# A change to a kernel

A Trainium2 kernel in Tile for eight cores. Each change is traced through the code before it is run; then its result is given, and at the end why.

## The reference

~~~python
import numpy as np
import jax
import jax.numpy as jnp
def _softmax(x, axis=-1):
    return jax.nn.softmax(x, axis=axis)
def _gelu(x):
    return jax.nn.gelu(x, approximate=True)
def _silu(x):
    return jax.nn.silu(x)
def _sigmoid(x):
    return jax.nn.sigmoid(x)
def _layernorm(x, axis=-1, eps=1e-05):
    m = jnp.mean(x, axis=axis, keepdims=True)
    v = jnp.var(x, axis=axis, keepdims=True)
    return (x - m) / jnp.sqrt(v + eps)
def _scatter_add(tgt, idx, src, axis=0):
    return tgt.at[idx].add(src)
def _segment_sum(src, seg, n):
    return jax.ops.segment_sum(src, seg, n)
kernel_name = 'mk_prb_d1_jaxref_r8_ab6775'
def setup_float32(seed: int=0):
    np.random.seed(seed)
    _w = jnp.asarray
    def _L0_attn_setup():
        import jax, jax.numpy as jnp
        import numpy as np
        NUM_HEADS = 16
        PAD_ID = 0.0
        key = jax.random.key(0)
        ks = jax.random.split(key, 9)
        B, T, C = (2, 256, 128)
        x = jax.random.normal(ks[0], (B, T, C), dtype=jnp.float32)
        lim = (6.0 / (C + C)) ** 0.5
        def w(k):
            return jax.random.uniform(k, (C, C), dtype=jnp.float32, minval=-lim, maxval=lim)
        def b(k):
            return jax.random.uniform(k, (C,), dtype=jnp.float32)
        return {'x': x, 'wq_w': w(ks[1]), 'wq_b': b(ks[2]), 'wk_w': w(ks[3]), 'wk_b': b(ks[4]), 'wv_w': w(ks[5]), 'wv_b': b(ks[6]), 'wo_w': w(ks[7]), 'wo_b': b(ks[8])}
    _L0_attn_in = _L0_attn_setup()
    def _L0_ffn_setup():
        import jax, jax.numpy as jnp
        import numpy as np
        N_EXP = 8
        TOP_K = 2
        CAPACITY_FACTOR = 1.25
        key = jax.random.key(0)
        ks = jax.random.split(key, 5)
        B, T, D = (4, 128, 128)
        H = 4 * D
        E = N_EXP
        x = jax.random.normal(ks[0], (B, T, D), jnp.float32)
        gate_w = jax.random.normal(ks[1], (D, E), jnp.float32) * 0.02
        c_fc = jax.random.normal(ks[2], (E, D, H), jnp.float32) * 0.02
        fc_bias = jnp.zeros((E, 1, H), jnp.float32)
        c_proj = jax.random.normal(ks[3], (E, H, D), jnp.float32) * 0.02
        proj_bias = jnp.zeros((E, 1, D), jnp.float32)
        return dict(x=x, gate_w=gate_w, c_fc=c_fc, fc_bias=fc_bias, c_proj=c_proj, proj_bias=proj_bias)
    _L0_ffn_in = _L0_ffn_setup()
    _d = {'L0_attn_x': _L0_attn_in['x'], 'L0_attn_wq_w': _L0_attn_in['wq_w'], 'L0_attn_wq_b': _L0_attn_in['wq_b'], 'L0_attn_wk_w': _L0_attn_in['wk_w'], 'L0_attn_wk_b': _L0_attn_in['wk_b'], 'L0_attn_wv_w': _L0_attn_in['wv_w'], 'L0_attn_wv_b': _L0_attn_in['wv_b'], 'L0_attn_wo_w': _L0_attn_in['wo_w'], 'L0_attn_wo_b': _L0_attn_in['wo_b'], 'L0_ffn_gate_w': _L0_ffn_in['gate_w'], 'L0_ffn_c_fc': _L0_ffn_in['c_fc'], 'L0_ffn_fc_bias': _L0_ffn_in['fc_bias'], 'L0_ffn_c_proj': _L0_ffn_in['c_proj'], 'L0_ffn_proj_bias': _L0_ffn_in['proj_bias']}
    _x0 = _d['L0_attn_x']
    _d['L0_attn_x'] = jax.random.normal(jax.random.fold_in(jax.random.key(0), 1), (8, 512, 128), dtype=_x0.dtype)
    del _x0
    return _d
def reference_float32(L0_attn_x, L0_attn_wq_w, L0_attn_wq_b, L0_attn_wk_w, L0_attn_wk_b, L0_attn_wv_w, L0_attn_wv_b, L0_attn_wo_w, L0_attn_wo_b, L0_ffn_gate_w, L0_ffn_c_fc, L0_ffn_fc_bias, L0_ffn_c_proj, L0_ffn_proj_bias):
    def _L0_attn_ref(x, wq_w, wq_b, wk_w, wk_b, wv_w, wv_b, wo_w, wo_b):
        import jax, jax.numpy as jnp
        import numpy as np
        NUM_HEADS = 16
        PAD_ID = 0.0
        B, T, C = x.shape
        H = NUM_HEADS
        Dh = C // H
        scale = Dh ** (-0.5)
        q = (x @ wq_w.T + wq_b).reshape(B, T, H, Dh)
        k = (x @ wk_w.T + wk_b).reshape(B, T, H, Dh)
        v = (x @ wv_w.T + wv_b).reshape(B, T, H, Dh)
        scores = jnp.einsum('bthd,bshd->bhts', q, k) * scale
        key_mask = (x[:, :, 0] != PAD_ID)[:, None, None, :]
        scores = jnp.where(key_mask, scores, -jnp.inf)
        attn = jax.nn.softmax(scores, axis=-1)
        out = jnp.einsum('bhts,bshd->bthd', attn, v).reshape(B, T, C)
        return out @ wo_w.T + wo_b
    def _L0_ffn_ref(x, gate_w, c_fc, fc_bias, c_proj, proj_bias):
        import jax, jax.numpy as jnp
        import numpy as np
        N_EXP = 8
        TOP_K = 2
        CAPACITY_FACTOR = 1.25
        B, T, D = x.shape
        n = B * T
        E, k = (N_EXP, TOP_K)
        cap = int(CAPACITY_FACTOR * n * k / E)
        xt = x.reshape(n, D)
        logits = xt @ gate_w
        top_logits, top_idx = jax.lax.top_k(logits, k)
        masked = jnp.full_like(logits, -jnp.inf)
        masked = masked.at[jnp.arange(n)[:, None], top_idx].set(top_logits)
        router_probs = jax.nn.softmax(masked, axis=-1)
        exp_mask = jax.nn.one_hot(top_idx, E, dtype=jnp.int32)
        exp_mask = jnp.transpose(exp_mask, (1, 0, 2))
        exp_rank = jnp.cumsum(exp_mask.reshape(k * n, E), axis=0) - 1
        exp_rank = exp_rank.reshape(k, n, E)
        exp_mask = exp_mask * (exp_rank < cap).astype(jnp.int32)
        used_capacity = jnp.sum(exp_mask, axis=(0, 1))
        exp_rank = jnp.sum(exp_mask * exp_rank, axis=-1)
        exp_weights = exp_mask.astype(x.dtype) * router_probs[None]
        rank_oh = jax.nn.one_hot(exp_rank, cap, dtype=x.dtype)
        cb_weight = jnp.einsum('kne,knc->nec', exp_weights, rank_oh)
        sec_mask = (cb_weight != 0).astype(x.dtype)
        exp_batches = jnp.einsum('nec,nd->ecd', sec_mask, xt)
        h = jnp.einsum('ecd,edh->ech', exp_batches, c_fc) + fc_bias
        h = jax.nn.gelu(h, approximate=False)
        exp_out = jnp.einsum('ech,ehd->ecd', h, c_proj) + proj_bias
        out = jnp.einsum('nec,ecd->nd', cb_weight, exp_out)
        return out.reshape(B, T, D)
    x = L0_attn_x
    xn = _layernorm(x, axis=-1)
    x = x + _L0_attn_ref(xn, L0_attn_wq_w, L0_attn_wq_b, L0_attn_wk_w, L0_attn_wk_b, L0_attn_wv_w, L0_attn_wv_b, L0_attn_wo_w, L0_attn_wo_b) + _L0_ffn_ref(xn, L0_ffn_gate_w, L0_ffn_c_fc, L0_ffn_fc_bias, L0_ffn_c_proj, L0_ffn_proj_bias)
    return x
_drawn_inputs = setup_float32
def setup_float32(seed=0):
    import zlib
    import numpy as np
    out = dict(_drawn_inputs(seed))
    spreads = {'L0_ffn_fc_bias': (0.0, 0.625), 'L0_ffn_proj_bias': (0.0, 0.1)}
    factors = {'L0_attn_wk_b': 8.0}
    for name, (base, spread) in spreads.items():
        noise = np.random.default_rng([zlib.crc32(name.encode()), seed]).standard_normal(out[name].shape)
        drawn = base * np.exp(spread * noise) if base else spread * noise
        out[name] = jnp.asarray(drawn.astype(out[name].dtype))
    for name, factor in factors.items():
        out[name] = (out[name] * factor).astype(out[name].dtype)
    return out
def setup_inputs():
    return {k: jnp.asarray(v).astype(jnp.bfloat16) for k, v in setup_float32(0).items()}
def reference(**inputs):
    out = reference_float32(**{k: v.astype(jnp.float32) for k, v in inputs.items()})
    return jax.tree.map(lambda v: v.astype(jnp.bfloat16), out)
~~~

## The kernel

This version passes the check below.

~~~python
from contextlib import ExitStack
import numpy as np
import concourse.bass as bass
import concourse.tile as tile
from concourse import mybir
from concourse.libnrt import (
    PhysicalAddress,
    get_dma_mask_from_physical,
    logical_to_physical_core_id,
)
F32 = mybir.dt.float32
BF = mybir.dt.bfloat16
U32 = mybir.dt.uint32
F16 = mybir.dt.float16
ALU = mybir.AluOpType
ACTF = mybir.ActivationFunctionType
AX = mybir.AxisListType
ET = mybir.EngineType
GROUPS = [list(range(8))]
ALL = ("core_a", "core_b", "hbm")
C0 = 192
HC = C0 // 2
NS = 8 * C0
def input_shard_spec():
    return {"L0_attn_x": (ALL, None, None)}
def b3(ap, shape, pat, **kw):
    return ap.rearrange(pat, **kw).to_broadcast(shape)
def kernel(tc, ins, outs):
    nc = tc.nc
    x = ins["L0_attn_x"]
    out = outs[0]
    CAP = 1280.0
    SCALE = 8 ** -0.5
    V_ = nc.vector
    G_ = nc.gpsimd
    A_ = nc.scalar
    T_ = nc.tensor
    lt = np.zeros((8, 8), np.float32)
    for p in range(8):
        lt[p, :p] = 1.0
    lt_dram = nc.inline_tensor(lt, name="lt_tab")
    yd = nc.dram_tensor("yd", [NS, 128], BF)
    with (
        tc.sbuf_pool(name="const", bufs=1) as cp,
        tc.sbuf_pool(name="work", bufs=1) as wp,
        tc.sbuf_pool(name="pp", bufs=5) as pp,
        tc.psum_pool(name="psS", bufs=2) as psS,
        tc.psum_pool(name="psV", bufs=2) as psV,
        tc.psum_pool(name="psM", bufs=2) as psM,
        tc.manual_schedule(),
        ExitStack() as stack,
    ):
        Y = wp.tile([HC, 16, 128], BF, name="Y")
        Yg = wp.tile([128, 2, 4, 128], BF, name="Yg")
        xgT = wp.tile([128, NS], BF, name="xgT")
        fin = [wp.tile([128, 256], BF, name=f"fin{h}") for h in range(2)]
        acc = wp.tile([128, 4, 128], F32, name="acc")
        NG = 14
        units = [("x", n) for n in range(NG)] + [("g", e) for e in range(8)] + [("x", n) for n in range(NG, 32)]
        live = {}
        hs = {}
        pvs = {}
        def pre_unit(u):
            if u >= len(units):
                return
            kind, n = units[u]
            S = psS.tile([128, 4, 256], F32, name="S", tag="S")
            live[u] = [S, None]
            if kind == "x":
                j, g, kt = n // 8, n % 8 // 4, n % 4
                for i in range(2):
                    if j < 2:
                        q_ = QM[:, :, 128 * j:128 * (j + 1)]
                    else:
                        q_ = QM[:, :, 256:512].rearrange("c i (b p) -> c i b p", p=128)[:, :, :, 64 * (j - 2):64 * (j - 1)]
                    T_.matmul(S[:, 2 * i:2 * i + 2, :].rearrange("p a b -> p (a b)"),
                              lhsT=KM[2 * g + i][:, 128 * kt:128 * (kt + 1)], rhs=q_, start=True, stop=True)
            else:
                for t in range(4):
                    T_.matmul(S[:, t, 0:C0], lhsT=W1[:, n, t:512:4], rhs=xgT[:, C0 * n:C0 * (n + 1)],
                              start=True, stop=True)
        def act_unit(u):
            kind, n = units[u]
            S = live[u][0]
            if kind == "x":
                P = pp.tile([128, 8, 128], BF, name="P", tag="P")
                A_.activation(P[:].rearrange("p h q -> p (h q)"), S[:].rearrange("p a b -> p (a b)"), ACTF.Exp, scale=SCALE)
            else:
                P = pp.tile([128, 4, C0], BF, name="H", tag="H")
                A_.activation(P[:], S[:, :, 0:C0], ACTF.Gelu)
            live[u][1] = P
        def post_unit(u):
            kind, n = units[u]
            P = live.pop(u)[1]
            if kind == "x":
                j, g, kt = n // 8, n % 8 // 4, n % 4
                if n % 8 == 0:
                    pvs[j] = psV.tile([128, 16, 9], F32, name="pv", tag="pv")
                for i in range(8):
                    h = 8 * g + i
                    T_.matmul(pvs[j][:, h, :], lhsT=P[:, i, :], rhs=V[:, kt, h, :],
                              start=(n % 8 == 0 and i == 0), stop=(kt == 3), skip_group_check=True)
            else:
                hs[n] = P
        def y_half(q):
            n, hf = q // 2, q % 2
            if q % 4 == 0:
                pvs["y"] = psM.tile([HC, 4, 128], F32, name="y", tag="m")
            y = pvs["y"]
            for t in range(4):
                T_.matmul(y[:, q % 4, :], lhsT=hs[n][:, t, HC * hf:HC * (hf + 1)], rhs=W2[:, n, t, :],
                          start=(t == 0), stop=(t == 3))
            if q % 4 == 3:
                e2 = n // 2
                V_.tensor_tensor(Y[:, 4 * e2:4 * e2 + 4, :].rearrange("p (e f) d -> p e f d", f=2),
                                 y[:].rearrange("p (e f) d -> p e f d", f=2),
                                 b3(pb[:, 2 * e2:2 * e2 + 2, :], [HC, 2, 2, 128], "p e (o d) -> p e o d", o=1), op=ALU.add)
                nc.sync.dma_start(out=yd[4 * HC * e2:4 * HC * (e2 + 1), :].rearrange("(c p) d -> p c d", p=HC),
                                  in_=Y[:, 4 * e2:4 * e2 + 4, :])
        ot = {}
        def fin1(j, half=2):
            pv = pvs[j]
            if half != 1:
                ot[j] = wp.tile([128, 16, 8], BF, name=f"o{j}")
            sl = [slice(0, 8), slice(8, 16), slice(0, 16)][half]
            n = sl.stop - sl.start
            rec = wp.tile([128, 16], F32, name=f"rec{j}{half}")
            V_.reciprocal(rec[:, sl], pv[:, sl, 8])
            V_.tensor_tensor(ot[j][:, sl, :], pv[:, sl, 0:8], b3(rec[:, sl], [128, n, 8], "p (h o) -> p h o", o=1), op=ALU.mult)
        def fin2(j):
            pso = psM.tile([128, 128], BF, name="pso", tag="m")
            T_.transpose(pso[:], ot[j][:].rearrange("p h d -> p (h d)"), ident[:])
            oT = wp.tile([128, 128], BF, name=f"oT{j}")
            V_.tensor_scalar(oT[:], pso[:], colsT[:, 1:2], None, op0=ALU.add)
            ot[j] = oT
        def fin3(j):
            psa = psM.tile([128, 256], F32, name="psa", tag="m")
            if j < 2:
                T_.matmul(psa[:, 0:128], lhsT=ot[j][:], rhs=WT[:, 3, :], start=True, stop=True)
                V_.tensor_tensor(acc[:, j, :], acc[:, j, :], psa[:, 0:128], op=ALU.add)
            else:
                sl = slice(64 * (j - 2), 64 * (j - 1))
                for b in range(2):
                    T_.matmul(psa[sl, 128 * b:128 * (b + 1)], lhsT=ot[j][:, 64 * b:64 * (b + 1)], rhs=WT[:, 3, :],
                              start=True, stop=True)
                V_.tensor_tensor(fin[1][sl, :], acc[sl, 2:4, :].rearrange("p j d -> p (j d)"), psa[sl, :], op=ALU.add)
        eps = cp.tile([128, 1], F32, name="eps")
        V_.memset(eps[:], 1e-5)
        ones = cp.tile([128, 128], BF, name="ones")
        V_.memset(ones[:], 1.0)
        eps4 = cp.tile([128, 4], F32, name="eps4")
        V_.memset(eps4[:], 1e-5)
        mhalf = cp.tile([128, 4], F32, name="mhalf")
        V_.memset(mhalf[:], -0.5)
        scr = cp.tile([128, 1], F32, name="scr")
        A_.activation(scr[:], eps[:], ACTF.Exp)
        KM = [wp.tile([128, 512], BF, name=f"KM{r}") for r in range(4)]
        QM = wp.tile([128, 4, 512], BF, name="QM")
        V_.memset(KM[0][:], 0.0)
        V_.memset(KM[1][:], 0.0)
        outbuf = [cp.tile([128, 8, 256], BF, name=f"outbuf{h}") for h in range(2)]
        V_.memset(outbuf[0][:], 0.0)
        ones1 = cp.tile([1, 128], F32, name="ones1")
        V_.memset(ones1[:], 1.0)
        ident = cp.tile([128, 128], BF, name="ident")
        G_.memset(ident[:], 0.0)
        G_.affine_select(out=ident[:], in_=ident[:], compare_op=ALU.not_equal, fill=1.0, base=0,
                         pattern=[[-1, 128]], channel_multiplier=1)
        hm = cp.tile([128, 16], F32, name="hm")
        G_.memset(hm[:], 1.0)
        G_.affine_select(out=hm[:], in_=hm[:], compare_op=ALU.is_ge, fill=0.0, base=0,
                         pattern=[[-8, 16]], channel_multiplier=1)
        G_.affine_select(out=hm[:], in_=hm[:], compare_op=ALU.is_ge, fill=0.0, base=7,
                         pattern=[[8, 16]], channel_multiplier=-1)
        hm4 = cp.tile([128, 4], F32, name="hm4")
        V_.tensor_reduce(hm4[:], hm[:].rearrange("p (r i) -> p i r", i=4), axis=AX.X, op=ALU.add)
        hx = cp.tile([128, 4, 128], BF, name="hx")
        G_.tensor_copy(hx[:], b3(hm4[:], [128, 4, 128], "p (h o) -> p h o", o=1))
        X = cp.tile([128, 4, 128], BF, name="X")
        nc.sync.dma_start(out=X[:], in_=x[:, :, :].rearrange("a (p j) c -> p (a j) c", j=4))
        W4 = [cp.tile([128, 128], BF, name=f"W4{i}") for i in range(4)]
        colb = cp.tile([128, 2], BF, name="colb")
        gw = cp.tile([128, 8], BF, name="gw")
        nc.sync.dma_start(out=W4[0][:], in_=ins["L0_attn_wq_w"][:, :])
        nc.sync.dma_start(out=W4[1][:], in_=ins["L0_attn_wk_w"][:, :])
        nc.sync.dma_start(out=colb[:, 0:1], in_=ins["L0_attn_wq_b"][:].rearrange("(c o) -> c o", o=1))
        nc.sync.dma_start(out=W4[2][:], in_=ins["L0_attn_wv_w"][:, :])
        nc.sync.dma_start(out=gw[:], in_=ins["L0_ffn_gate_w"][:, :])
        nc.sync.dma_start(out=W4[3][:], in_=ins["L0_attn_wo_w"][:, :])
        nc.sync.dma_start(out=colb[:, 1:2], in_=ins["L0_attn_wv_b"][:].rearrange("(c o) -> c o", o=1))
        W1 = cp.tile([128, 8, 512], BF, name="W1")
        W1b = cp.tile([128, 8, 512], BF, name="W1b")
        nc.sync.dma_start(out=W1[127:128, :, :], in_=ins["L0_ffn_fc_bias"][:, :, :].rearrange("e o h -> o e h"))
        for h in range(2):
            sl = slice(4 * h, 4 * h + 4)
            nc.sync.dma_start(out=W1[0:127, sl, :], in_=ins["L0_ffn_c_fc"][sl, 0:127, :].rearrange("e d h -> d e h"))
            nc.sync.dma_start(out=W1b[0:127, sl, :],
                              in_=ins["L0_ffn_c_fc"][sl, 127:128, :].rearrange("e o h -> o e h").broadcast_to([127, 4, 512]))
        px = psS.tile([128, 2, 512], F32, name="px", tag="S")
        pst = psV.tile([128, 4, 128], BF, name="pst", tag="pv")
        pK = psV.tile([128, 512], F32, name="pK", tag="pv")
        psw = psM.tile([128, 4, 128], BF, name="psw", tag="m")
        pA = psM.tile([128, 128], F32, name="pA", tag="m")
        st = wp.tile([128, 4, 6], F32, name="st")
        mv = wp.tile([128, 4, 2], F32, name="mv")
        rstd = wp.tile([128, 4], F32, name="rstd")
        ve = wp.tile([128, 4], F32, name="ve")
        xn = wp.tile([128, 4, 128], BF, name="xn")
        xT = wp.tile([128, 512], BF, name="xT")
        xnT = wp.tile([128, 512], BF, name="xnT")
        qT = wp.tile([128, 512], BF, name="qT")
        colsT = cp.tile([128, 2], F32, name="colsT")
        WT = cp.tile([128, 4, 128], BF, name="WT")
        S48 = [128, 4, 8]
        S248 = [128, 2, 4, 8]
        pre = wp.tile(S248, F32, name="pre")
        psg = px[:, 1, 0:40].rearrange("p (j e) -> p j e", e=8)
        def rpow(a, b):
            G_.tensor_tensor(ve[:, a:b], mv[:, a:b, 1], eps4[:, a:b], op=ALU.add)
            G_.tensor_tensor(rstd[:, a:b], ve[:, a:b], mhalf[:, a:b], op=ALU.pow)
        def warmup(n, o=pK):
            for _ in range(n):
                T_.matmul(o[:, 0:128], lhsT=ones[:], rhs=ones[:], start=True, stop=True)
        def qmask(i):
            V_.tensor_scalar(QM[:, i, 128:512], qT[:, 128:512], hm4[:, i:i + 1], None, op0=ALU.mult)
        def kmask(r):
            V_.tensor_copy(KM[r][32 * r:32 * r + 32, :], kb[32 * r:32 * r + 32, :])
        def norm(j, eng=V_):
            eng.tensor_scalar(xn[:, j, :], X[:, j, :], mv[:, j, 0:1], rstd[:, j:j + 1],
                              op0=ALU.subtract, op1=ALU.mult)
            if j < 3:
                T_.transpose(pst[:, j, :], xn[:, j, :], ident[:])
        warmup(17)
        for j in range(4):
            T_.matmul(px[:, 0, 128 * j:128 * (j + 1)], lhsT=X[:, j, :], rhs=ident[:], start=True, stop=True)
        for i in range(2):
            T_.transpose(psw[:, i, :], W4[i][:], ident[:])
        warmup(8)
        V_.bn_stats(st[:, 0, :], X[:, 0, :])
        V_.bn_aggr(mv[:, 0, :], st[:, 0, :])
        rpow(0, 1)
        A_.copy(WT[:, 0:2, :], psw[:, 0:2, :])
        for j in range(1, 4):
            V_.bn_stats(st[:, j, :], X[:, j, :])
        for j in range(1, 4):
            V_.bn_aggr(mv[:, j, :], st[:, j, :])
        rpow(1, 4)
        norm(0)
        T_.transpose(psw[:, 2, :], W4[2][:], ident[:])
        warmup(2)
        A_.copy(xT[:], px[:, 0, :])
        V_.tensor_copy(colsT[:, 0:1], colb[:, 0:1])
        V_.tensor_copy(xnT[:, 0:128], pst[:, 0, :])
        T_.matmul(pK[:, 0:128], lhsT=WT[:, 1, :], rhs=xnT[:, 0:128], start=True, stop=True)
        T_.matmul(pA[:], lhsT=WT[:, 0, :], rhs=xnT[:, 0:128], start=True, stop=True)
        for j in range(4):
            T_.matmul(psg[:, j, :], lhsT=xT[:, 128 * j:128 * (j + 1)], rhs=gw[:], start=True, stop=True)
        T_.matmul(psg[:, 4, :], lhsT=ones[:], rhs=gw[:], start=True, stop=True)
        for r in range(2):
            A_.copy(KM[r][32 * r:32 * r + 32, 0:128], pK[32 * r:32 * r + 32, 0:128])
        A_.copy(WT[:, 2, :], psw[:, 2, :])
        V_.memset(pre[:, :, 0, :], 0.0)
        norm(1)
        V_.tensor_scalar(qT[:, 0:128], pA[:], colsT[:, 0:1], None, op0=ALU.add)
        norm(2)
        norm(3, G_)
        T_.transpose(pst[:, 3, :], xn[:, 3, :], ident[:])
        V_.tensor_tensor(QM[:, :, 0:128], b3(qT[:, 0:128], [128, 4, 128], "p (o q) -> p o q", o=1), hx[:], op=ALU.mult)
        pre_unit(0)
        lg = wp.tile(S48, F32, name="lg")
        V_.tensor_copy(lg[:], psg[:, 4:5, :].to_broadcast(S48))
        V_.tensor_copy(xnT[:, 128:512], pst[:, 1:4, :].rearrange("p a b -> p (a b)"))
        T_.matmul(pK[:, 128:512], lhsT=WT[:, 1, :], rhs=xnT[:, 128:512], start=True, stop=True)
        km = wp.tile([128, 4], F32, name="km")
        V = wp.tile([128, 4, 16, 9], BF, name="V")
        V_.tensor_tensor(km[:], X[:, :, 0], mv[:, :, 0], op=ALU.not_equal)
        V_.tensor_tensor(lg[:], lg[:], mv[:, :, 0:1].to_broadcast(S48), op=ALU.mult)
        V_.tensor_tensor(lg[:], psg[:, 0:4, :], lg[:], op=ALU.subtract)
        for r in range(2):
            V_.tensor_copy(KM[r][32 * r:32 * r + 32, 128:256], pK[32 * r:32 * r + 32, 128:256])
        warmup(8, pA)
        pre_unit(1)
        T_.transpose(psw[:, 3, :], W4[3][:], ident[:])
        kb = wp.tile([128, 512], BF, name="kb")
        V_.tensor_copy(kb[:], pK[:])
        for r in range(2):
            V_.tensor_copy(KM[r][32 * r:32 * r + 32, 256:512], kb[32 * r:32 * r + 32, 256:512])
        V_.tensor_copy(WT[:, 3, :], psw[:, 3, :])
        V_.tensor_copy(V[:, :, :, 8], b3(km[:], [128, 4, 16], "p (j o) -> p j o", o=1))
        psv = psM.tile([128, 4, 128], F32, name="psv", tag="m")
        for j in range(4):
            T_.matmul(psv[:, j, :], lhsT=xnT[:, 128 * j:128 * (j + 1)], rhs=WT[:, 2, :], start=True, stop=True)
        def vcols(j):
            V_.tensor_scalar(V[:, j, :, 0:8], psv[:, j, :].rearrange("p (h d) -> p h d", d=8),
                             km[:, j:j + 1], None, op0=ALU.mult)
        def route_q():
            psq = psM.tile([128, 384], F32, name="psq", tag="m")
            T_.matmul(psq[:], lhsT=WT[:, 0, :], rhs=xnT[:, 128:512], start=True, stop=True)
            V_.tensor_scalar(qT[:, 128:512], psq[:], colsT[:, 0:1], None, op0=ALU.add)
        upper = cp.tile([128, 128], BF, name="upper")
        G_.affine_select(out=upper[:], in_=ones[:], compare_op=ALU.is_gt, fill=0.0, base=0,
                         pattern=[[1, 128]], channel_multiplier=-1)
        iota8 = cp.tile([128, 8], F32, name="iota8")
        G_.iota(iota8[:], pattern=[[1, 8]], base=0, channel_multiplier=0, allow_small_or_imprecise_dtypes=True)
        rowno = cp.tile([128, C0], F16, name="rowno")
        G_.iota(rowno[:], pattern=[[1, C0]], base=1, channel_multiplier=0, allow_small_or_imprecise_dtypes=True)
        bo = cp.tile([128, 128], BF, name="bo")
        nc.sync.dma_start(out=bo[:], in_=ins["L0_attn_wo_b"][:].rearrange("(o c) -> o c", o=1).broadcast_to([128, 128]))
        W2 = cp.tile([128, 8, 4, 128], BF, name="W2")
        nc.sync.dma_start(out=W2[:], in_=ins["L0_ffn_c_proj"][:, :, :].rearrange("e (p t) d -> p e t d", t=4))
        pb = cp.tile([HC, 8, 128], BF, name="pb")
        nc.sync.dma_start(out=pb[:], in_=ins["L0_ffn_proj_bias"][:, :, :].rearrange("e o d -> o e d").broadcast_to([HC, 8, 128]))
        pid = nc.sync.partition_id()
        ltm = cp.tile([128, 8], F32, name="ltm")
        nc.sync.dma_start(out=ltm[:], in_=lt_dram[bass.ds(pid, 1), :].broadcast_to([128, 8]))
        m8 = wp.tile([128, 4, 8], F32, name="m8")
        i8 = wp.tile([128, 4, 8], U32, name="i8")
        i8f = wp.tile([128, 2, 4], F32, name="i8f")
        oh = wp.tile(S248, F32, name="oh")
        tot = wp.tile([128, 2, 8], BF, name="tot")
        lower = wp.tile([128, 2, 8], F32, name="lower")
        mine = wp.tile([1, 16], F32, name="mine")
        slot = wp.tile([128, 2, 4], F32, name="slot")
        vk = wp.tile([128, 2, 4], F32, name="vk")
        gidx = wp.tile([128, 2, 4], U32, name="gidx")
        xs = wp.tile([128, 4, 128], BF, name="xs")
        G = wp.tile([128, 4, NS], BF, name="G")
        ohs = wp.tile(S48, F32, name="ohs")
        rsel = wp.tile(S48, F32, name="rsel")
        every = wp.tile([1, 8, 16], F32, name="every")
        dl = wp.tile([128, 4], F32, name="dl")
        ed = wp.tile([128, 4], F32, name="ed")
        wk = wp.tile([128, 2, 4], F32, name="wk")
        wf = wp.tile([128, 2, 4], F32, name="wf")
        for r in (2, 3):
            G_.memset(KM[r][:], 0.0)
        def w1_bias(t):
            sl = slice(2 * t, 2 * t + 2)
            G_.tensor_tensor(W1[0:127, sl, :], W1[0:127, sl, :], W1b[0:127, sl, :], op=ALU.subtract)
        G_.tensor_copy(xs[:], xn[:])
        G_.memset(xs[:, :, 127:128], 1.0)
        w1_bias(0)
        w1_bias(1)
        G_.memset(outbuf[1][:], 0.0)
        w1_bias(2)
        w1_bias(3)
        def route_a():
            vcols(0)
            for j in range(4):
                V_.max(m8[:, j, :], lg[:, j, :])
            V_.tensor_tensor(dl[:], m8[:, :, 1], m8[:, :, 0], op=ALU.subtract)
            vcols(1)
            V_.tensor_tensor(dl[:], dl[:], rstd[:], op=ALU.mult)
            for j in range(4):
                V_.max_index(i8[:, j, :], m8[:, j, :], lg[:, j, :])
            kmask(2)
            kmask(3)
            V_.tensor_copy(i8f[:].rearrange("p k j -> p j k"), i8[:, :, 0:2])
            vcols(2)
            V_.tensor_tensor(oh[:], b3(iota8[:], S248, "p (a b e) -> p a b e", a=1, b=1),
                             b3(i8f[:], S248, "p k (j o) -> p k j o", o=1), op=ALU.is_equal)
            vcols(3)
            V_.tensor_copy(pre[:, :, 1, :], oh[:, :, 0, :])
            V_.tensor_tensor(pre[:, :, 2, :], oh[:, :, 0, :], oh[:, :, 1, :], op=ALU.add)
            V_.tensor_tensor(pre[:, :, 3, :], pre[:, :, 2, :], oh[:, :, 2, :], op=ALU.add)
            V_.tensor_tensor(tot[:], pre[:, :, 3, :], oh[:, :, 3, :], op=ALU.add)
        def route_b():
            psc = psM.tile([128, 2, 16], F32, name="psc", tag="m")
            T_.matmul(psc[:, 0, :], lhsT=upper[:], rhs=tot[:].rearrange("p k e -> p (k e)"), start=True, stop=True)
            T_.matmul(psc[:, 1, :], lhsT=ones[:], rhs=tot[:].rearrange("p k e -> p (k e)"), start=True, stop=True)
            V_.tensor_copy(lower[:], psc[:, 0, :].rearrange("p (k e) -> p k e", k=2))
            V_.tensor_copy(mine[:], psc[0:1, 1, :])
            V_.tensor_tensor(pre[:], pre[:], b3(lower[:], S248, "p k (o e) -> p k o e", o=1), op=ALU.add)
            qmask(0)
            a48 = wp.tile(S48, F32, name="a48")
            V_.tensor_tensor(a48[:], pre[:, 0], pre[:, 1], op=ALU.add)
            V_.tensor_tensor(ohs[:], oh[:, 0], oh[:, 1], op=ALU.add)
            qmask(1)
            V_.scalar_tensor_tensor(rsel[:], a48[:], 1.0, ohs[:], op0=ALU.add, op1=ALU.mult)
            qmask(2)
            qmask(3)
        def route_c():
            tmp2 = wp.tile(S248, F32, name="tmp2")
            V_.tensor_tensor(tmp2[:], oh[:], b3(rsel[:], S248, "p (o j) e -> p o j e", o=1), op=ALU.mult)
            V_.tensor_reduce(vk[:], tmp2[:], axis=AX.X, op=ALU.add)
            V_.scalar_tensor_tensor(slot[:], i8f[:], float(C0), vk[:], op0=ALU.mult, op1=ALU.add)
            V_.tensor_scalar(vk[:], vk[:], float(C0), None, op0=ALU.is_le)
            V_.scalar_tensor_tensor(gidx[:], slot[:], 1.0, vk[:], op0=ALU.subtract, op1=ALU.mult)
        def hot(e):
            for j in range(4):
                V_.tensor_scalar(G[:, j, C0 * e:C0 * (e + 1)], rowno[:], rsel[:, j, e:e + 1], None, op0=ALU.is_equal)
        def moe_in(t):
            n = 2 * C0
            ps = psM.tile([128, n], F32, name=f"psxg{t}", tag="m")
            for j in range(4):
                T_.matmul(ps[:], lhsT=xs[:, j, :], rhs=G[:, j, n * t:n * (t + 1)], start=(j == 0), stop=(j == 3))
            V_.tensor_copy(xgT[:, n * t:n * (t + 1)], ps[:])
        def exchange(cc):
            inc = cc.remote_dma_broadcast_einops(every[:], mine[:], remote_sem=cc.sems[3], repeat="R p f -> S p R f")
            cc.wait_inc(cc.sems[3], inc, acquire=[every[:]])
            G_.tensor_tensor(acc[:], X[:], b3(bo[:], [128, 4, 128], "p (o c) -> p o c", o=1), op=ALU.add)
        def weights_a():
            A_.activation(ed[:], dl[:], ACTF.Exp)
        def weights_b():
            V_.tensor_scalar(wk[:, 1, :], ed[:], 1.0, None, op0=ALU.add)
            V_.reciprocal(wk[:, 0, :], wk[:, 1, :])
            V_.tensor_tensor(wk[:, 1, :], wk[:, 0, :], ed[:], op=ALU.mult)
            pse = psM.tile([128, 8, 16], F32, name="pse", tag="m")
            T_.matmul(pse[:].rearrange("p r e -> p (r e)"), lhsT=ones1[:], rhs=every[:].rearrange("p r e -> p (r e)"),
                      start=True, stop=True)
            cnt = wp.tile([128, 8, 16], F32, name="cnt")
            V_.tensor_tensor(cnt[:], pse[:], b3(ltm[:], [128, 8, 16], "p (r o) -> p r o", o=1), op=ALU.mult)
            base = wp.tile([128, 2, 8], F32, name="base")
            V_.tensor_reduce(base[:].rearrange("p k e -> p (k e)"), cnt[:].rearrange("p r e -> p e r"), axis=AX.X, op=ALU.add)
            tot1 = wp.tile([128, 8], F32, name="tot1")
            V_.tensor_reduce(tot1[:], pse[:, :, 0:8].rearrange("p r e -> p e r"), axis=AX.X, op=ALU.add)
            V_.tensor_tensor(base[:, 1, :], base[:, 1, :], tot1[:], op=ALU.add)
            V_.tensor_tensor(pre[:], pre[:], b3(base[:], S248, "p k (o e) -> p k o e", o=1), op=ALU.add)
            keep = wp.tile(S248, F32, name="keep")
            V_.tensor_scalar(keep[:], pre[:], CAP, None, op0=ALU.is_lt)
            V_.tensor_tensor(keep[:], keep[:], oh[:], op=ALU.mult)
            V_.tensor_reduce(wf[:], keep[:], axis=AX.X, op=ALU.add)
            V_.tensor_tensor(wf[:], wf[:], wk[:], op=ALU.mult)
            V_.tensor_tensor(wf[:], wf[:], vk[:], op=ALU.mult)
        def gather():
            for j in range(4):
                for k in range(2):
                    G_.indirect_dma_start(Yg[:, k, j, :], None, yd[:, :],
                                          bass.IndirectOffsetOnAxis(gidx[:, k, j:j + 1], 0))
        def combine(j, last):
            V_.scalar_tensor_tensor(acc[:, j, :], Yg[:, 0, j, :], wf[:, 0, j:j + 1], acc[:, j, :], op0=ALU.mult, op1=ALU.add)
            o_ = fin[j // 2][:, 128 * (j % 2):128 * (j % 2 + 1)] if last else acc[:, j, :]
            V_.scalar_tensor_tensor(o_, Yg[:, 1, j, :], wf[:, 1, j:j + 1], acc[:, j, :], op0=ALU.mult, op1=ALU.add)
        def ship(h):
            b = min(h, 1)
            sl = [slice(0, 128), slice(0, 64), slice(64, 128)][h]
            for arm in tc.SwitchCoreId([ET.Pool], n=256):
                r = arm.logical % 8
                src = logical_to_physical_core_id(arm.logical, arm.node_id_4, trn_type="TRN2")
                dst = logical_to_physical_core_id(arm.logical - r, arm.node_id_4, trn_type="TRN2")
                pa = PhysicalAddress.from_phys(dst)
                cc.remote_dma(outbuf[b][sl, r, :], fin[b][sl, :], remote_sem=cc.sems[h], pid=pa.pnc,
                              routing_id=arm.pa.rid, dma_engine_mask=get_dma_mask_from_physical(src, dst))
                if r == 0:
                    n = 0
                    for rr in range(8):
                        s2 = logical_to_physical_core_id(arm.logical + rr, arm.node_id_4, trn_type="TRN2")
                        n += bin(get_dma_mask_from_physical(s2, dst)).count("1")
                    cc.wait_inc(cc.sems[h], n, acquire=[outbuf[b][sl, :, :]])
            ov = out[:, :, :].rearrange("r (p q) c -> p r (q c)", p=128)
            nc.sync.dma_start(out=ov[sl, :, 256 * b:256 * (b + 1)], in_=outbuf[b][sl, :, :])
        route_a()
        cc = stack.enter_context(tc.collective(replica_groups=GROUPS, sems=4,
                                               shared_outs=[every[:], outbuf[0][:], outbuf[1][:]]))
        xu = {n: u for u, (k, n) in enumerate(units) if k == "x"}
        gu = {n: u for u, (k, n) in enumerate(units) if k == "g"}
        hooks = {}
        def at(u, f, *a):
            hooks.setdefault(u, []).append((f, a))
        at(1, route_q)
        at(3, route_b)
        at(4, lambda: V_.tensor_copy(colsT[:, 1:2], colb[:, 1:2]))
        at(4, exchange, cc)
        for e in range(8):
            at(5 + e, hot, e)
        at(6, weights_a)
        for t, u in enumerate((8, 10, 12, 12)):
            at(u, moe_in, t)
        at(gu[2], route_c)
        for j in range(4):
            if j < 3:
                at(xu[8 * j + 7], fin1, j)
            if j < 3:
                at(xu[8 * j + 7] + 2, fin2, j)
            if j < 2:
                at(xu[8 * j + 7] + 3, fin3, j)
        at(gu[7] + 4, weights_b)
        at(gu[7] + 4, gather)
        last = len(units) - 1
        at(last - 5, combine, 0, True)
        at(last - 4, combine, 1, True)
        at(last - 4, ship, 0)
        at(last - 3, fin1, 3, 0)
        at(last - 3, combine, 2, False)
        at(last - 2, combine, 3, False)
        at(last - 2, fin3, 2)
        at(last - 1, ship, 1)
        q = 0
        for u, n in enumerate((0, 1, 2, 2, 2, 2, 2, 2, 1, 1, 1)):
            for _ in range(n):
                at(gu[0] + u, y_half, q)
                q += 1
        for u in range(len(units)):
            act_unit(u)
            pre_unit(u + 2)
            post_unit(u)
            for f, a_ in hooks.get(u, []):
                f(*a_)
        fin1(3, 1)
        fin2(3)
        fin3(3)
        ship(2)
~~~

## The check

Each version is built for the chip and then run in the instruction-level simulator with its race detector on. The run must end, and the outputs must be finite and agree with the reference within bounds. A version can fail by a data race, a semaphore race, a deadlock, NaN or inf, wrong values, a read of memory that it has not written, or a refusal by the build. The simulator fills memory that was never written with NaN and refuses most reads of bytes that still belong to an earlier tile. Tile gives a tile its slot at its first write; tiles of one tag take their slots in the order in which the code first writes them, while other ready work may be reordered; a deadlock over slots is found when the kernel is built. The race detector takes semaphore waits and drains, with what follows from them, as order. Queue order serves between TensorE's matmuls and transposes, except in the row-tile case below; on another engine it does not order a compute instruction's write after an earlier compute instruction's read, whatever the distance. It also counts as data races, when nothing orders them, two engines on one PSUM bank and 32-partition quadrant, reads included; two matmuls from different row tiles of one tiling mode into one bank and quadrant; and two Pool instructions in which different Q7 cores both read or both write the same 16 partitions, the cores being counted from each operand's start partition. A wait on an engine's compute instruction covers its earlier compute instructions. Most reads of SBUF or PSUM bytes last written under another tensor's name are refused, padding included.

## Change 1, to the kernel above

~~~diff
--- before.py
+++ after.py
@@ -46,7 +46,7 @@
         tc.sbuf_pool(name="pp", bufs=5) as pp,
         tc.psum_pool(name="psS", bufs=2) as psS,
         tc.psum_pool(name="psV", bufs=2) as psV,
-        tc.psum_pool(name="psM", bufs=2) as psM,
+        tc.psum_pool(name="psM", bufs=1) as psM,
         tc.manual_schedule(),
         ExitStack() as stack,
     ):
@@ -55,7 +55,7 @@
         xgT = wp.tile([128, NS], BF, name="xgT")
         fin = [wp.tile([128, 256], BF, name=f"fin{h}") for h in range(2)]
         acc = wp.tile([128, 4, 128], F32, name="acc")
-        NG = 14
+        NG = 13
         units = [("x", n) for n in range(NG)] + [("g", e) for e in range(8)] + [("x", n) for n in range(NG, 32)]
         live = {}
         hs = {}
@@ -105,7 +105,7 @@
         def y_half(q):
             n, hf = q // 2, q % 2
             if q % 4 == 0:
-                pvs["y"] = psM.tile([HC, 4, 128], F32, name="y", tag="m")
+                pvs["y"] = psM.tile([HC, 4, 128], F32, name="y", tag="g")
             y = pvs["y"]
             for t in range(4):
                 T_.matmul(y[:, q % 4, :], lhsT=hs[n][:, t, HC * hf:HC * (hf + 1)], rhs=W2[:, n, t, :],
@@ -199,7 +199,7 @@
         px = psS.tile([128, 2, 512], F32, name="px", tag="S")
         pst = psV.tile([128, 4, 128], BF, name="pst", tag="pv")
         pK = psV.tile([128, 512], F32, name="pK", tag="pv")
-        psw = psM.tile([128, 4, 128], BF, name="psw", tag="m")
+        psw = psM.tile([128, 4, 128], BF, name="psw", tag="g")
         pA = psM.tile([128, 128], F32, name="pA", tag="m")
         st = wp.tile([128, 4, 6], F32, name="st")
         mv = wp.tile([128, 4, 2], F32, name="mv")
@@ -287,7 +287,7 @@
             V_.tensor_copy(KM[r][32 * r:32 * r + 32, 256:512], kb[32 * r:32 * r + 32, 256:512])
         V_.tensor_copy(WT[:, 3, :], psw[:, 3, :])
         V_.tensor_copy(V[:, :, :, 8], b3(km[:], [128, 4, 16], "p (j o) -> p j o", o=1))
-        psv = psM.tile([128, 4, 128], F32, name="psv", tag="m")
+        psv = psM.tile([128, 4, 128], F32, name="psv", tag="g")
         for j in range(4):
             T_.matmul(psv[:, j, :], lhsT=xnT[:, 128 * j:128 * (j + 1)], rhs=WT[:, 2, :], start=True, stop=True)
         def vcols(j):
@@ -386,15 +386,18 @@
             V_.scalar_tensor_tensor(slot[:], i8f[:], float(C0), vk[:], op0=ALU.mult, op1=ALU.add)
             V_.tensor_scalar(vk[:], vk[:], float(C0), None, op0=ALU.is_le)
             V_.scalar_tensor_tensor(gidx[:], slot[:], 1.0, vk[:], op0=ALU.subtract, op1=ALU.mult)
-        def hot(e):
+        def hot(t):
             for j in range(4):
-                V_.tensor_scalar(G[:, j, C0 * e:C0 * (e + 1)], rowno[:], rsel[:, j, e:e + 1], None, op0=ALU.is_equal)
-        def moe_in(t):
+                for e in (2 * t, 2 * t + 1):
+                    V_.tensor_scalar(G[:, j, C0 * e:C0 * (e + 1)], rowno[:], rsel[:, j, e:e + 1], None, op0=ALU.is_equal)
+        def moe_in(t, js):
             n = 2 * C0
-            ps = psM.tile([128, n], F32, name=f"psxg{t}", tag="m")
-            for j in range(4):
-                T_.matmul(ps[:], lhsT=xs[:, j, :], rhs=G[:, j, n * t:n * (t + 1)], start=(j == 0), stop=(j == 3))
-            V_.tensor_copy(xgT[:, n * t:n * (t + 1)], ps[:])
+            for j in js:
+                if j == 0:
+                    pvs["xg"] = psM.tile([128, n], F32, name=f"psxg{t}", tag="g")
+                T_.matmul(pvs["xg"][:], lhsT=xs[:, j, :], rhs=G[:, j, n * t:n * (t + 1)], start=(j == 0), stop=(j == 3))
+                if j == 3:
+                    V_.tensor_copy(xgT[:, n * t:n * (t + 1)], pvs["xg"][:])
         def exchange(cc):
             inc = cc.remote_dma_broadcast_einops(every[:], mine[:], remote_sem=cc.sems[3], repeat="R p f -> S p R f")
             cc.wait_inc(cc.sems[3], inc, acquire=[every[:]])
@@ -461,11 +464,12 @@
         at(3, route_b)
         at(4, lambda: V_.tensor_copy(colsT[:, 1:2], colb[:, 1:2]))
         at(4, exchange, cc)
-        for e in range(8):
-            at(5 + e, hot, e)
+        for t, u in enumerate((5, 7, 9, 11)):
+            at(u, hot, t)
         at(6, weights_a)
-        for t, u in enumerate((8, 10, 12, 12)):
-            at(u, moe_in, t)
+        for t, js, u in ((0, (0,), 7), (0, (1,), 8), (0, (2,), 9), (0, (3,), 10), (1, (0,), 10), (1, (1,), 11),
+                         (1, (2, 3), 12), (2, range(4), 13), (3, range(4), 14)):
+            at(u, moe_in, t, js)
         at(gu[2], route_c)
         for j in range(4):
             if j < 3:
@@ -474,7 +478,7 @@
                 at(xu[8 * j + 7] + 2, fin2, j)
             if j < 2:
                 at(xu[8 * j + 7] + 3, fin3, j)
-        at(gu[7] + 4, weights_b)
+        at(gu[7] + 5, weights_b)
         at(gu[7] + 4, gather)
         last = len(units) - 1
         at(last - 5, combine, 0, True)
@@ -486,7 +490,7 @@
         at(last - 2, fin3, 2)
         at(last - 1, ship, 1)
         q = 0
-        for u, n in enumerate((0, 1, 2, 2, 2, 2, 2, 2, 1, 1, 1)):
+        for u, n in enumerate((0, 1, 1, 2, 1, 1, 2, 4, 1, 1, 1, 1)):
             for _ in range(n):
                 at(gu[0] + u, y_half, q)
                 q += 1
~~~

### Trace

1. The diff, hunk by hunk:
   - `psM` goes from `bufs=2` to `bufs=1`.
   - `NG` goes from 14 to 13, which moves all `xu`/`gu` indices.
   - `y` moves to tag "g".
   - `psw` moves to tag "g"; `pA` stays on "m".
   - `psv` moves to tag "g".
   - `hot(t)` now does two experts per call. `moe_in(t, js)` spreads one accumulation over calls, keeping its tile in `pvs["xg"]`, tag "g".
   - `hot` is hooked at 5, 7, 9, 11; `moe_in` pieces at 7 to 14.
   - `weights_b` moves to `gu[7] + 5`; `gather` stays at `gu[7] + 4`.
   - The `y_half` count tuple grows from 11 to 12 entries.

2. PSUM space. `S` is 4*256*4 = 4096 bytes, two banks, times 2 slots = 4 banks. `psV` takes 2 banks. `psM` now has two tags with one slot each, at most 2048 bytes (`y` is 4*128*4 = 2048): 2 banks. The total is 8, exactly the banks that the Trainium skill's PSUM page gives. `psxg` is 384*4 = 1536 bytes, within one bank. Space closes.

3. Unit indices with `NG = 13`. Units 0..12 are x0..x12, units 13..20 are g0..g7, and unit 21 is x13. So `gu[0]` = 13, `gu[7]` = 20, `xu[7]` = 7, `xu[15]` = 23, `xu[23]` = 31, `last` = 39.

4. Tag "g" with one slot: can a first write wait on a release that comes later in the code? The order is `psw`, `psv`, psxg0..3, then y tiles. The last read of `psw` is `V_.tensor_copy(WT[:, 3, :], psw[:, 3, :])`, before the matmuls of `psv`. The last read of `psv` is `vcols(3)` in `route_a`, before the unit loop. psxg0 is written at 7, 8, 9, 10 and copied at 10. In the hook list of 10, `(0,(3,))` precedes `(1,(0,))`, so psxg1 opens after that copy. psxg1 ends at 12; psxg2 is whole at 13, psxg3 at 14. The `y_half` hooks are registered later, so at 14 the first y tile follows psxg3. No cycle on "g".

5. Tag "m" with one slot: `pA` is read into `qT[:, 0:128]` and last written by `warmup(8, pA)`. `psq` is at 1, `psc` at 3, `pso` of j=0 at 9, `psa` at 10. At 25, `fin2(1)` is registered before `weights_b`, so `pso` is read by its `tensor_scalar` before `pse` is written; `psa` of j=1 is at 26. `pse` is read by `cnt` and `tot1` inside `weights_b`. Later, `fin2(2)` is at 33, `fin3(2)` at 37, `fin2(3)` and `fin3(3)` after the loop. Each tile is used up before the next opens.

6. Does the stretched accumulation lose its sum? `start=(j == 0)` clears bits in its own bank, and between units 7 and 10 the other matmuls go to `S`, `pv` and the "m" bank. By the Trainium skill's PSUM page, `first_mm` clears only the 2 KiB bank that it writes, in the quadrants written. No other group opens in the "g" bank before j = 3. For `y`, each `q % 4` group runs its four matmuls consecutively; a later start clears bits but leaves the earlier data. This closes.

7. Are `G` and `xgT` written before use? `hot(0)` at 5 precedes the matmul at 7; `hot(1)` at 7 precedes 10; `hot(2)` at 9 precedes 13; `hot(3)` at 11 precedes 14. `rsel` comes from `route_b` at 3. `hot(t)` covers columns 2*C0*t to 2*C0*(t+1), the same 384 columns as `moe_in(t)`. `pre_unit(13)` for g0 runs in trip 11, after the copy at 10. `pre_unit(15)` for g2 runs in trip 13, after t=1 at 12. g4 runs in trip 15, after 13. g6 runs in trip 17, after 14. All are in order.

8. `y_half` hooks, from the tuple (0,1,1,2,1,1,2,4,1,1,1,1), sum 16. q0 at 14, q1 at 15, q2 and q3 at 16, q4 at 17, q5 at 18, q6 and q7 at 19, q8..q11 at 20, q12 at 21, q13 at 22, q14 at 23, q15 at 24. `hs[n]` is set in `post_unit(13 + n)`: q8..q11 need g4 and g5, set at 17 and 18. q12 needs g6, set at 19. No missing key. H slots, five: H5 at act 18 needs H0, used last by q1 at 15; H6 at 19 needs H1, used last at 16; H7 at 20 needs H2, used last at 18. Fine.

9. `pv` slots: `pvs[1]` opens at unit 8 and is read by `fin1(1)` at 23. `pvs[2]` opens at x16, unit 24, in the slot of `pvs[0]`, read at 7. `pvs[3]` opens at unit 32, after 23. No cycle.

10. `yd`: who writes it before `gather` reads it? The write is `nc.sync.dma_start(out=yd[4 * HC * e2:4 * HC * (e2 + 1), :]...)` at `q % 4 == 3`: q3 at 16 (rows 0..383), q7 at 19 (384..767), q11 at 20 (768..1151), q15 at 24 (rows 1152..1535). `gather` is hooked at `gu[7] + 4` = 24, the same unit as q15. The order within a hook list is registration order, from `.append((f, a))`. `at(gu[7] + 4, gather)` stands before the loop that registers `y_half`. So at unit 24 the eight gathers are traced first, then `y_half(15)` and its DMA to rows 1152..1535.

11. Compared with the passing code: `gu[0]` = 14 and the tuple had 11 entries, so q15 fell at 24 while `gather` fell at 21 + 4 = 25. The twelfth entry removed that one-unit margin. Tile derives dependencies from traced order, so the gather waits for the three earlier writes, and the fourth write waits for the gather. It is an ordered read before write, not a race.

12. Do the gathers touch those rows? `slot` is `i8f * C0 + rank`, and `gidx` is `(slot - 1) * vk`. Experts 6 and 7 give rows 1152..1535. With 512 tokens choosing two of eight experts, and gate scores with no expert bias, about a quarter of the 1024 choices hit them. `yd` is a fresh DRAM tensor with no other writer, so these rows hold the NaN fill. `combine` multiplies `Yg[:, 0, j, :]` by `wf` and adds it to `acc`; even a zero weight keeps NaN. The NaN reaches `fin` and the output.

13. `weights_b` at 25: `wf` is used first by `combine(0, True)` at 34. `vk` and `gidx` come from `route_c` at `gu[2]` = 15. `every` is acquired at 4. Nothing here fails.

14. Weighing: slots, banks and accumulation close. The certain fault is `gather` traced before the last `yd` write, with a dependency that fixes the wrong order on every schedule. It should show as NaN carried from unwritten DRAM rows. The other possible label is a refused read of unwritten memory, but the described refusal concerns bytes of an earlier tile, while never-written memory is NaN-filled. The forecast is NaN.

Verdict before the run: it produces NaN or inf (chance of passing: 3 in 100).

### Result

The version produced NaN or inf.

~~~text
concourse.bass_interp.WorkerFailure: Worker process crashed during simulation: 1 (exit code 1), 2 (exit code 1), 3 (exit code 1), 4 (exit code 1), 5 (exit code 1), 7 (exit code 1), 8 (exit code 1)
Worker 1 raised bass_rust.NonfiniteError: yd has 2816 nan elements, 17.1875% of the runs that the gather moves
(The other workers' errors are in this exception's `raised`, and on stderr.)
~~~

## Trying a fix

Steps 10 and 12 found it. Worker 1's 2816 NaN elements are 22 rows of 128, and 17.1875% is 22 of the 128 rows one gather moves. The `gather` must follow `y_half(15)`; moving it to unit 25 keeps the change's twelve-entry `y_half` spread.

~~~diff
--- before.py
+++ after.py
@@ -480,5 +480,5 @@
                 at(xu[8 * j + 7] + 3, fin3, j)
         at(gu[7] + 5, weights_b)
-        at(gu[7] + 4, gather)
+        at(gu[7] + 5, gather)
         last = len(units) - 1
         at(last - 5, combine, 0, True)
~~~

At unit 25 no `y_half` is hooked, so all four writes of `yd` precede the eight gathers in traced order, and each gather waits for them. The indices stay from unit 15, and the first `combine` is at 34. No slot or bank changes. The "m" tiles `pso`, `pse` and `psa` still close in turn. What remains is a fault hidden behind the early stop, which the recount of slots and hooks makes unlikely. Chance of passing: 95 in 100.

The patched version passed the check.

The pass confirms that tracing the gathers after the last write of `yd` is enough; the patched version was not run on a chip. The patch cures the fault. It gives up only unit 24 for `gather`, which returns to 25, its unit in the passing kernel. Ending the tuple in `1, 2` instead of `1, 1, 1` would put q = 15 at 23 and serve too, at the cost of some of the spread.

## Why change 1 failed

The deciding rule is Tile's: the order in which accesses are traced fixes which waits for which. The code makes that order, since `hooks` keeps registration order. Before the change the two hooks stood one unit apart, so registration order did not matter.

A chip would be harmed too (not run): the gather would fetch whatever those `yd` rows held before the last block was written, and `combine` would add it into the result.

The trace in hindsight. The forecast was right, by the right cause. Steps 10 and 11 decided it, and both recount correctly. Step 12 overreaches in "The NaN reaches `fin` and the output": the message stops the run at the gather, before any `combine`. Its estimate of a quarter, 32 of 128 rows, is above the count reported for one gather but of the same order. Step 1 is false in "moves all `xu`/`gu` indices": every `gu` index falls by one, but among the `xu` only `xu[13]` changes, from 13 to 21. The forecast does not rest on it, since step 3 gives the right units. The patched version keeps the new bank tags and the split `moe_in`, and its pass agrees with the closures of steps 2 to 9. The trace named no second fault, and the run showed none.

To carry over. When hooks are keyed to units and a count tuple or a unit offset changes, recompute the unit of the last producer and of its consumer. The consumer must not come in the earlier unit; where they coincide, compare the order in which the two hooks are registered.
